# A change to a kernel

A Trainium2 kernel in raw Bass for eight cores. Each change is traced through the code before it is run; then its result is given, and at the end why.

## The inputs

From the reference program:

~~~python
kernel_name = 'mk_prb_d1_jaxref_1024_8d1682'
def setup_inputs(seed: int = 0):
    np.random.seed(seed)
    _w = jnp.asarray
    def _L0_attn_setup():
        import jax, jax.numpy as jnp
        import numpy as np
        HEADS = 16
        DIM_HEAD = 64
        SCALE = 8.0
        NUM_NULL_KV = 2
        NON_CAUSAL_PREFIX = 64
        LN_EPS = 1e-05
        def _l2norm(t):
            n = jnp.sqrt(jnp.sum(t * t, axis=-1, keepdims=True))
            return t / jnp.maximum(n, 1e-12)
        def _layer_norm(x, gamma):
            mu = jnp.mean(x, axis=-1, keepdims=True)
            var = jnp.mean((x - mu) ** 2, axis=-1, keepdims=True)
            return (x - mu) * jax.lax.rsqrt(var + LN_EPS) * gamma
        key = jax.random.key(seed)
        ks = jax.random.split(key, 6)
        b, n, dim = (2, 2048, 1024)
        inner = HEADS * DIM_HEAD
        return {'x': jax.random.normal(ks[0], (b, n, dim), jnp.float32), 'gamma': jnp.ones((dim,), jnp.float32), 'Wq': jax.random.normal(ks[1], (dim, inner), jnp.float32) * dim ** (-0.5), 'Wkv': jax.random.normal(ks[2], (dim, 2 * DIM_HEAD), jnp.float32) * dim ** (-0.5), 'q_scale': jnp.ones((DIM_HEAD,), jnp.float32), 'k_scale': jnp.ones((DIM_HEAD,), jnp.float32), 'null_kv': jax.random.normal(ks[3], (2, NUM_NULL_KV, DIM_HEAD), jnp.float32), 'Wout': jax.random.normal(ks[4], (inner, dim), jnp.float32) * inner ** (-0.5)}
    _L0_attn_in = _L0_attn_setup()
    def _L0_ffn_setup():
        import jax, jax.numpy as jnp
        import numpy as np
        EPS = 1e-05
        def _quantize(W):
            gamma = jnp.mean(jnp.abs(W))
            return jnp.clip(jnp.round(W / (gamma + EPS)), -1.0, 1.0)
        key = jax.random.key(seed)
        k_x, k_w1, k_b1, k_w2, k_b2 = jax.random.split(key, 5)
        n_embd = 1024
        d_ff = 4 * n_embd
        B, S = (4, 4096)
        bound1 = 1.0 / np.sqrt(n_embd)
        bound2 = 1.0 / np.sqrt(d_ff)
        x = jax.random.normal(k_x, (B, S, n_embd), dtype=jnp.float32)
        W1 = jax.random.uniform(k_w1, (d_ff, n_embd), jnp.float32, -bound1, bound1)
        b1 = jax.random.uniform(k_b1, (d_ff,), jnp.float32, -bound1, bound1)
        W2 = jax.random.uniform(k_w2, (n_embd, d_ff), jnp.float32, -bound2, bound2)
        b2 = jax.random.uniform(k_b2, (n_embd,), jnp.float32, -bound2, bound2)
        return {'x': x, 'W1': W1, 'b1': b1, 'W2': W2, 'b2': b2}
    _L0_ffn_in = _L0_ffn_setup()
    _d = {
        "L0_attn_x": _L0_attn_in["x"],
        "L0_attn_gamma": _L0_attn_in["gamma"],
        "L0_attn_Wq": _L0_attn_in["Wq"],
        "L0_attn_Wkv": _L0_attn_in["Wkv"],
        "L0_attn_q_scale": _L0_attn_in["q_scale"],
        "L0_attn_k_scale": _L0_attn_in["k_scale"],
        "L0_attn_null_kv": _L0_attn_in["null_kv"],
        "L0_attn_Wout": _L0_attn_in["Wout"],
        "L0_ffn_W1": _L0_ffn_in["W1"],
        "L0_ffn_b1": _L0_ffn_in["b1"],
        "L0_ffn_W2": _L0_ffn_in["W2"],
        "L0_ffn_b2": _L0_ffn_in["b2"],
    }
    _x0 = _d["L0_attn_x"]
    _d["L0_attn_x"] = jax.random.normal(jax.random.fold_in(jax.random.key(seed), 1), (8, 2048, 1024), dtype=_x0.dtype)
    del _x0
    return _d
~~~

## The kernel

This version passes the check below. Parts that the changes do not touch are left out, as marked.

~~~python
import contextlib
import numpy as np
import ml_dtypes
import concourse.bass as bass
import concourse.mybir as mybir
from concourse.bass_utils import run_bass_kernel_spmd
F32 = mybir.dt.float32
BF16 = mybir.dt.bfloat16
FP8 = mybir.dt.float8e4
F32R = mybir.dt.float32r
AF = mybir.ActivationFunctionType
ALU = mybir.AluOpType
# ... lines 13 to 16 left out
SCALE = 8.0
T, D, H, F, PRE = 2048, 1024, 16, 4096, 64
NT, ND, NF, NB, NP, BW = 16, 8, 32, 4, 8, 512
NJ = 128
def make_consts():
    t = np.arange(128)[None, :]
    kk = np.arange(128)[:, None]
    m0 = kk <= t
    m1 = m0 | ((t < PRE) & (kk < PRE))
    blk = np.zeros((128, 128), np.float32)
# ... lines 27 to 38 stand in the diff
MASKN = {}
for _s, (_b, _p, _c) in enumerate(STEPS):
# ... lines 41 to 44 left out
for _s, (_b, _p, _c) in enumerate(STEPS):
    AVS[_s + (3 if _c == 0 else 2)].append(_s)
for _l in AVS:
    _l.sort()
# ... lines 49 to 147 stand in the diff
for _u in range(NW):
    _l = 8 + _u * 48 // 10
    for _k in range(4):
        put(3, _l + _k, "w", _u, 2 * _k, 2 * _k + 2)
# ... lines 152 to 192 stand in the diff
    else:
# ... lines 194 to 242 stand in the diff
    W2r = dW2T.rearrange("(c p) d -> c p d", p=128)
    stack = contextlib.ExitStack()
    def sem(name):
        return stack.enter_context(nc.semaphore(name))
    def sb(name, shape, dtype):
        return stack.enter_context(nc.sbuf_tensor(name, shape, dtype))
    pst = contextlib.ExitStack()
    ps = pst.enter_context(nc.psum_tensor("ps", [128, 4, 512], F32))
    pav = pst.enter_context(nc.psum_tensor("pav", [128, 2, 512], F32))
# ... lines 252 to 256 left out
    QO = sb("QO", [128, ND, T], BF16)
    Wqb = sb("Wqb", [128, ND, D], BF16)
    stg = sb("stg", [128, 4, D], F32)
    atmp = sb("atmp", [128, D], BF16)
# ... lines 261 to 275 stand in the diff
    nks = sb("nks", [128, 2], F32)
    cmax = sb("cmax", [128, 1], F32)
    negC = sb("negC", [128, 1], F32)
    epsc = sb("epsc", [128, 1], F32)
    tiny = sb("tiny", [128, 1], F32)
    mv = sb("mv", [128, NB, 4, 2], F32)
    lnv = sb("lnv", [128, NB, 4], F32)
# ... lines 283 to 290 stand in the diff
    thr = sb("thr", [128, 2], F32)
# ... lines 292 to 310 stand in the diff
    r2 = contextlib.ExitStack()
    W1q = r2.enter_context(nc.sbuf_tensor("W1q", [128, ND, F], FP8))
    W2q = r2.enter_context(nc.sbuf_tensor("W2q", [128, NF, D], FP8))
    r3 = contextlib.ExitStack()
    attnT = r3.enter_context(nc.sbuf_tensor("attnT", [128, 6, 2, BW], BF16))
    khsT = r3.enter_context(nc.sbuf_tensor("khsT", [128, T], BF16))
    sq = r3.enter_context(nc.sbuf_tensor("sq", [128, 512], F32R))
    rs = r3.enter_context(nc.sbuf_tensor("rs", [128, 512], F32))
    qf = r3.enter_context(nc.sbuf_tensor("qf", [128, 2, 512], F32))
# ... lines 320 to 322 left out
    r3pad = r3.enter_context(nc.sbuf_tensor("r3pad", [128, 8, 1024], BF16))
    xw = r3.enter_context(nc.sbuf_tensor("xw", [128, 4, 512], F32))
# ... lines 325 to 337 stand in the diff
    s_s8r = sem("s_s8r")
    s_cmax = sem("s_cmax")
    s_negC = sem("s_negC")
    s_nksq = sem("s_nksq")
    s_nkmm = sem("s_nkmm")
# ... lines 343 to 352 stand in the diff
    s_wgp = sem("s_wgp")
# ... lines 354 to 359 stand in the diff
    s_mv = sem("s_mv")
    s_lnv = sem("s_lnv")
# ... lines 362 to 365 left out
    s_um = sem("s_um")
    s_sqa = sem("s_sqa")
    s_sqp = sem("s_sqp")
    s_qf = sem("s_qf")
    s_ss = sem("s_ss")
    s_uln = sem("s_uln")
    s_urs = sem("s_urs")
    s_khs = sem("s_khs")
# ... lines 374 to 381 stand in the diff
    s_avs = sem("s_avs")
    s_av = sem("s_av")
# ... lines 384 to 390 left out
    s_gmm = sem("s_gmm")
# ... lines 392 to 406 left out
    def bank(key):
        if key in WBANK:
            return pw[:, WBANK[key], :]
        if key[0] == "cm":
            return pav[:, 0, 256 * key[1]:256 * key[1] + 256]
        if key[0] == "v":
            return pav[:, 1, :]
        return ps[:, 2, :] if key[0] == "q" else ps[:, 3, :]
    def wait_mul(eng, key):
        if key[0] == "k":
            eng.wait_ge(s_khs, key[1] + 1)
        else:
            eng.wait_ge(s_qmul, NP * key[1] + key[2] + 1)
    def work_wait(pe, key):
# ... lines 421 to 438 stand in the diff
            pe.wait_ge(s_thr, 2)
    ACCB = [pav[:, 0, :], pav[:, 1, :], pw[:, 0, :], pw[:, 1, :]]
    def tensor(pe):
# ... lines 442 to 446 left out
                pe.wait_ge(s_xnT[k], 16 * b)
        def stage(s):
# ... lines 449 to 456 stand in the diff
                if g == 1:
                    pe.wait_ge(s_cen, 2)
                pe.wait_ge(s_od, 16)
                for c in range(ND):
                    if g == 0 and c < 4:
# ... lines 462 to 468 stand in the diff
                k = s[1]
                pe.wait_ge(s_id, 16)
                pe.wait_ge(s_xn, k + 1)
# ... lines 472 to 487 stand in the diff
                    work_wait(pe, s[:2])
                    pe.wait_ge(s_wkv, 2)
                    tokens_ready(B)
                for c in range(c0, c1):
                    mm = pe.matmul(bank(s[:2]), Wkk[:, c, :], xnT[:, c, B * BW:(B + 1) * BW],
# ... lines 493 to 521 left out
            elif kind == "ss":
# ... lines 523 to 525 left out
                if key in SQA:
                    pe.wait_ge(s_sqa, SQA[key] + 1)
                else:
                    pe.wait_ge(s_sqp, SQP[key] + 1)
                pe.matmul(bank(s), blkr[:], sq[:], start=True,
                          stop=True).then_inc(s_ss, 1)
# ... lines 532 to 539 stand in the diff
                if c0 == 0:
                    work_wait(pe, s[:2])
                    pe.wait_ge(s_wout, 16)
                    pe.wait_ge(s_oT[i % 4], 16 * (i // 4 + 1))
                for c in range(c0, c1):
                    mm = pe.matmul(bank(s[:2]), QO[:, c, i * 128:(i + 1) * 128], Wqb[:, c, hh * 512:hh * 512 + 512],
                                   start=(c == 0), stop=(c == ND - 1))
                if c1 == ND:
                    mm.then_inc(s_w, 1)
        def scores(st):
            b, p, c = STEPS[st]
            j0 = max(0, c - 4 * b) * 128
            if c == 0:
                pe.wait_ge(s_qmul, NP * b + p + 1)
# ... lines 554 to 561 stand in the diff
        def values(st):
            b, p, c = STEPS[st]
            pr = b * NP + p
            r = max(0, c - 4 * b)
            if c == 0:
                pe.wait_ge(s_v, b + 1)
# ... lines 568 to 575 stand in the diff
                    pe.wait_ge(s_mask, MASKN[st])
                for hh in range(2):
                    mm = pe.matmul(pav[:, hh, qt * 65:qt * 65 + 65],
                                   attnT[:, st % 6, hh, qt * 128:(qt + 1) * 128], vones[:, c, :],
# ... lines 580 to 594 stand in the diff
        for sl in range(NS + LAG):
            if sl < NS:
# ... lines 597 to 602 left out
        for g in range(NB):
            for fc in range(NF):
# ... lines 605 to 612 left out
                mm.then_inc(s_mm1, 1)
            for jj in range(4):
                for hh in range(2):
                    i = g * 4 + jj
# ... lines 617 to 623 stand in the diff
                        pe.wait_ge(s_y, n - 3)
                    if n >= NW:
                        pe.wait_ge(s_oT[jj], 16 * NB)
# ... lines 627 to 629 left out
                    for fc in range(NF):
# ... lines 631 to 634 left out
                        mm = pe.matmul(ACCB[n % 4], h_sb[:, fc, jj * 128:(jj + 1) * 128],
                                       W2q[:, fc, hh * 512:hh * 512 + 512], start=(fc == 0 and n < NW),
                                       stop=(fc == NF - 1))
                    mm.then_inc(s_acc, 1)
# ... lines 639 to 665 stand in the diff
            slot = u % 4
            ve.wait_ge(s_stg[slot], 16 * (u // 4 + 1))
# ... lines 668 to 696 left out
        def stage(s):
# ... lines 698 to 710 left out
            elif kind == "ln3":
# ... lines 712 to 727 left out
                ve.tensor_scalar(xnbf[:, k, :], xr_sb[:, k, :], rstd[:, B, k:k + 1], nmr[:, B, k:k + 1], ALU.mult,
                                 ALU.add).then_inc(s_xn, 1)
# ... lines 730 to 747 stand in the diff
                ve.tensor_copy(vones[:, 4 * B:4 * B + 4, 0:64],
# ... lines 749 to 763 stand in the diff
                                            ALU.mult, ALU.mult).then_inc(s_khs, 1)
                else:
                    b, p = key[1], key[2]
                    ve.tensor_tensor(QO[:, p, b * BW:(b + 1) * BW], src, rs[:],
                                     ALU.mult).then_inc(s_qmul, 1)
# ... lines 769 to 779 left out
                ve.tensor_scalar(thr[:], bank(("g2",))[:, 0:2], 0.5 / (F * D), 0.5 * Q_EPS, ALU.mult,
                                 ALU.add).then_inc(s_thr, 1)
                ve.tensor_scalar(nthr[:], bank(("g2",))[:, 0:2], -0.5 / (F * D), -0.5 * Q_EPS, ALU.mult,
                                 ALU.add).then_inc(s_thr, 1)
# ... lines 784 to 807 left out
        for n in range(2 * NT):
            i, hh = divmod(n, 2)
# ... lines 810 to 812 left out
            ve.tensor_tensor(stg[:, i % 4, hh * 512:hh * 512 + 512], ACCB[n % 4],
# ... lines 814 to 824 stand in the diff
            if kind == "ln2":
                B = s[1]
                if B == 0:
                    k = s[2]
                    ac.wait_ge(s_mv, k + 1)
                    ac.activation(lnv[:, 0, k:k + 1], mv[:, 0, k, 1:2], AF.Ln, bias=epsc[:, 0:1]).then_inc(s_lnv, 1)
# ... lines 831 to 837 left out
            elif kind == "nk":
# ... lines 839 to 841 left out
                ac.activation(nkr[:], nkl[:], AF.Exp, scale=-0.5).then_inc(s_nkr, 1)
            elif kind == "xt":
                k = s[1]
                ac.wait_ge(s_xt, k + 1)
                ac.activation(xnT[:, :, k * 128:(k + 1) * 128], psb[:, k, :].rearrange("p (c t) -> p c t", c=ND),
# ... lines 847 to 883 stand in the diff
            ac.activation(attnT[:, st % 6, :, j0:512], ps[:, 2 * (st % 2):2 * (st % 2) + 2, 0:512 - j0], AF.Exp,
                          bias=negC[:, 0:1]).then_inc(s_exp, 1)
        for s in PREL:
            stage(s)
        ac.wait_ge(s_negC, 1)
# ... lines 889 to 895 left out
        for g in range(NB):
            for fc in range(NF):
# ... lines 898 to 904 left out
                if g == 0 and fc == 24:
                    for j in range(4):
                        ac.wait_ge(s_oT[j], 16 * NB)
                if g > 0 and fc == 0:
# ... lines 909 to 918 stand in the diff
        gp.tensor_copy(Wvb[:], wkv32[:, :, 64:128]).then_inc(s_wkv, 1)
        def stage(s):
            kind = s[0]
# ... lines 922 to 954 stand in the diff
            if st in MASKN:
                b, p, c = STEPS[st]
                j0 = (c - 4 * b) * 128
# ... lines 958 to 963 left out
        gp.dma_start(out=b2_sb[:], in_=db2.broadcast_to([128, D])).then_inc(s_b2, 16)
        gp.wait_ge(s_b2, 16)
        for i in range(NT):
            gp.wait_ge(s_xf[i % 4], 16 * (i // 4 + 1))
            gp.tensor_tensor(stg[:, i % 4, :], stg[:, i % 4, :], b2_sb[:], ALU.add).then_inc(s_xb, 1)
# ... lines 969 to 978 stand in the diff
            nload[0] += 1
            if u >= NJ:
                return
            if u >= 4:
                sy.wait_ge(s_wfree, u - 3)
# ... lines 984 to 986 left out
        def stage(s):
# ... lines 988 to 997 left out
            elif kind == "xld":
                B = s[1]
# ... lines 1000 to 1021 left out
        for sl in range(NS + LAG):
            for s in SCHED[sl]:
                stage(s)
            for st in AVS[sl]:
                pr = pair_end(st)
# ... lines 1027 to 1033 stand in the diff
                        sy.dma_start_transpose(QO[:, :, i * 128:(i + 1) * 128], o_sb[:, k, :]).then_inc(s_oT[k], 16)
        for _ in range(NJ - NJA):
            load()
        sy.wait_ge(s_wfree, NJ)
# ... lines 1038 to 1076 left out
def kernel(L0_attn_x, L0_attn_gamma, L0_attn_Wq, L0_attn_Wkv, L0_attn_q_scale,
           L0_attn_k_scale, L0_attn_null_kv, L0_attn_Wout, L0_ffn_W1, L0_ffn_b1,
           L0_ffn_W2, L0_ffn_b2):
    def arr(a):
        return np.ascontiguousarray(a, dtype=np.float32)
    x = arr(np.asarray(L0_attn_x))
# ... lines 1083 to 1109 stand in the diff
~~~

## The check

Each version is built for the chip and then run in the instruction-level simulator with its race detector on. The run must end, and the outputs must be finite and agree with the reference within bounds. A version can fail by a data race, a semaphore race, a deadlock, NaN or inf, wrong values, a read of memory that it has not written, or a refusal by the build. The simulator fills memory that was never written with NaN and refuses most reads of bytes that still belong to an earlier tile.

## Change 1, to the kernel above

~~~diff
--- before.py
+++ after.py
@@ -27,12 +27,9 @@
     blk[0:64, 0:64] = 1.0
     blk[64:128, 64:128] = 1.0
     return {
-        "c_mask": np.stack([m0, m1], 1).astype(ml_dtypes.bfloat16),
-        "c_ones_d": np.full((128, 128), 1.0 / D, ml_dtypes.bfloat16),
-        "c_ones_f": np.ones((128, 128), np.float32),
-        "c_blk": blk,
         "c_ident": np.eye(128).astype(ml_dtypes.bfloat16),
-    }
+        "c_od_mask": np.concatenate([np.full((128, 128), 1.0 / D), m0, m1], 1).astype(ml_dtypes.bfloat16),
+    }, blk
 STEPS = [(b, p, c) for b in range(NB) for p in range(NP) for c in range(4 * b + 4)]
 NS = len(STEPS)
 FIRST = [STEPS.index((b, 0, 0)) for b in range(NB)] + [NS]
@@ -49,99 +46,87 @@
 def pair_end(st):
     b, p, c = STEPS[st]
     return b * NP + p if c == 4 * b + 3 else None
-NGROUP = [[(0, 2), (2, 4), (4, 6), (6, 8)], [(0, 2), (2, 4), (4, 6), (6, 8)], [(0, 2), (2, 4), (4, 8)], [(0, 8)]]
-NULLS = [(b, g) for b in range(NB) for g in range(len(NGROUP[b]))]
-NIDX = {key: n for n, key in enumerate(NULLS)}
-NCUM = [sum(len(NGROUP[a]) for a in range(b + 1)) for b in range(NB)]
-def null_of(b, p):
-    for g, (p0, p1) in enumerate(NGROUP[b]):
-        if p0 <= p < p1:
-            return NIDX[b, g]
 PREL = [("ln1", 0, 0), ("ln2", 0, 0), ("ln1", 0, 1), ("ln2", 0, 1), ("ln3", 0, 0), ("xt", 0), ("ln1", 0, 2),
         ("ln2", 0, 2), ("ln3", 0, 1), ("xt", 1), ("ln1", 0, 3), ("ln2", 0, 3), ("ln3", 0, 2), ("xt", 2),
-        ("ln3", 0, 3), ("wga", 0), ("wga", 1), ("wgp", 0, 2), ("wga", 2), ("xt", 3), ("wga", 3), ("wgp", 0, 3),
-        ("s8",), ("nk",), ("k", 0, 0, 8), ("cm", 0), ("sq", ("k", 0)), ("cen", 0), ("ss", ("k", 0)), ("rs", ("k", 0)),
-        ("mul", ("k", 0)), ("q", 0, 0, 0, 8), ("sq", ("q", 0, 0)), ("cen", 1), ("v", 0, 0), ("v", 0, 1),
-        ("ss", ("q", 0, 0)), ("rs", ("q", 0, 0)), ("mul", ("q", 0, 0)), ("nulls",),
-        ("q", 0, 1, 0, 4), ("wgp", 1, 0), ("wgp", 1, 1), ("wgp", 1, 2), ("wgp", 1, 3), ("xld", 1)]
+        ("s8",), ("nk",), ("ln3", 0, 3), ("xt", 3), ("wga", 0), ("wga", 1), ("wgp", 0, 2), ("wga", 2), ("wga", 3),
+        ("wgp", 0, 3), ("k", 0, 0, 8), ("sq", ("k", 0)), ("cm", 0), ("cen", 0), ("ss", ("k", 0)), ("ln", ("k", 0)),
+        ("ex", ("k", 0)), ("q", 0, 0, 0, 8), ("sq", ("q", 0, 0)), ("mul", ("k", 0)), ("v", 0, 0), ("v", 0, 1),
+        ("ss", ("q", 0, 0)), ("ln", ("q", 0, 0)), ("ex", ("q", 0, 0)), ("cen", 1), ("mul", ("q", 0, 0)),
+        ("v", 0, 2), ("v", 0, 3), ("q", 0, 1, 0, 8), ("nulls",), ("vev", 0), ("qf", ("q", 0, 1)),
+        ("sq", ("q", 0, 1))]
+PREL += [("wgp", g, j) for g in (1, 2, 3) for j in range(4)] + [("xld", 1)]
 SCHED = [[] for _ in range(NS + LAG)]
+SLOT = {s: -1 for s in PREL}
 def put(b, l, *stage):
     SCHED[FIRST[b] + l].append(stage)
+    SLOT[stage] = FIRST[b] + l
+EARLY = [("k", 0), ("k", 1), ("q", 1, 0)] + [("q", 0, p) for p in range(NP)]
+DIRECT = [("k", 0), ("q", 0, 0)]
 def put_chunk(b, l, key, parts):
     for k in range(parts):
         put(b, l + k, *key, k * 8 // parts, (k + 1) * 8 // parts)
     l += parts
-    if key[1] > 0:
-        put(b, l - 1, "qf", key)
-        l += 1
-    put(b, l - 1, "sq", key)
-    put(b, l, "ss", key)
-    put(b, l, "rs", key)
-    put(b, l + 1, "mul", key)
+    put(b, l, "qf", key)
+    if key in EARLY:
+        put(b, l, "sq", key)
+        put(b, l + 2, "ss", key)
+        put(b, l + 2, "ln", key)
+        put(b, l + 3, "ex", key)
+        put(b, l + 4, "mul", key)
+    else:
+        put(b, l + 1, "sq", key)
+        put(b, l + 3, "ss", key)
+        put(b, l + 4, "ln", key)
+        put(b, l + 5, "ex", key)
+        put(b, l + 6, "mul", key)
 def put_values(b, l, B):
     for k in range(4):
         put(b, l + k // 2, "v", B, k)
     put(b, l + 2, "vev", B)
-def put_null(b, l, B, g):
-    put(b, l, "null", B, g)
-    put(b, l + 1, "nexp", B, g)
 def put_ln(b, l, B, d):
     for k in range(4):
         put(b, l + d * k, "ln1", B, k)
     put(b, l + 4 * d, "ln2", B)
     for k in range(4):
         put(b, l + 4 * d + 1 + d * k, "ln3", B, k)
-put(0, 0, "q", 0, 1, 4, 8)
-put(0, 0, "sq", ("q", 0, 1))
-put(0, 0, "v", 0, 2)
-put(0, 0, "v", 0, 3)
-put(0, 0, "vev", 0)
-put(0, 0, "cm", 1)
-put(0, 0, "cen", 2)
-put(0, 1, "ss", ("q", 0, 1))
-put(0, 1, "rs", ("q", 0, 1))
+put(0, 0, "ss", ("q", 0, 1))
+put(0, 0, "ln", ("q", 0, 1))
+put(0, 1, "ex", ("q", 0, 1))
 put(0, 2, "mul", ("q", 0, 1))
-put(0, 2, "cen", 3)
-put_null(0, 3, 0, 0)
-for _g in (2, 3):
-    for _k in range(4):
-        put(0, 1 + 8 * (_g - 2) + _k, "wgp", _g, _k)
-    put(0, 5 + 8 * (_g - 2), "cm", _g)
-    put(0, 6 + 8 * (_g - 2), "cen", 2 * _g)
-    put(0, 8 + 8 * (_g - 2), "cen", 2 * _g + 1)
-for _p in range(2, NP):
-    put_chunk(0, 4 * _p - 6, ("q", 0, _p), 2)
-    if _p % 2 == 1:
-        put_null(0, 4 * _p - 2, 0, _p // 2)
-put_ln(0, 3, 1, 1)
-put(0, 13, "xld", 2)
-put_values(0, 21, 1)
-put_chunk(0, 24, ("k", 1), 2)
-put_chunk(0, 27, ("q", 1, 0), 2)
-put_chunk(1, 0, ("q", 1, 1), 2)
-put_null(1, 4, 1, 0)
-for _p in range(2, NP):
-    put_chunk(1, 6 * _p - 7, ("q", 1, _p), 4)
-    if _p % 2 == 1:
-        put_null(1, 6 * _p - 1, 1, _p // 2)
+for _g, _l in ((1, -1), (2, 2), (3, 6)):
+    if _g == 1:
+        PREL += [("cm", 1), ("cmc", 1), ("cen", 2)]
+        put(0, 1, "cen", 3)
+    else:
+        put(0, _l, "cm", _g)
+        put(0, _l + 1, "cmc", _g)
+        put(0, _l + 2, "cen", 2 * _g)
+        put(0, _l + 4, "cen", 2 * _g + 1)
+for _p, _l in zip(range(2, NP), (0, 4, 8, 11, 14, 18)):
+    put_chunk(0, _l, ("q", 0, _p), 2)
+put_ln(0, 5, 1, 1)
+put(0, 15, "xld", 2)
+put_chunk(0, 21, ("k", 1), 2)
+put_chunk(0, 24, ("q", 1, 0), 2)
+put_chunk(0, 28, ("q", 1, 1), 2)
+put_values(0, 30, 1)
 put_ln(1, 2, 2, 3)
 put(1, 28, "xld", 3)
-put_values(1, 41, 2)
-put_chunk(1, 44, ("k", 2), 4)
-put_chunk(1, 50, ("q", 2, 0), 4)
-put_chunk(1, 56, ("q", 2, 1), 4)
-put_null(2, 0, 2, 0)
+for _p in range(2, NP):
+    put_chunk(1, 6 * _p - 10, ("q", 1, _p), 4)
+put_chunk(1, 38, ("k", 2), 4)
+put_chunk(1, 44, ("q", 2, 0), 4)
+put_chunk(1, 50, ("q", 2, 1), 4)
+put_values(1, 55, 2)
 put_ln(2, 2, 3, 3)
-for _p in range(2, NP):
-    put_chunk(2, 6 * _p - 11, ("q", 2, _p), 4)
-put_null(2, 14, 2, 1)
-put_null(2, 38, 2, 2)
+put_chunk(1, 57, ("q", 2, 2), 4)
+for _p in range(3, NP):
+    put_chunk(2, 6 * _p - 18, ("q", 2, _p), 4)
 for _p in range(NP):
-    put_chunk(2, 37 + 6 * _p, ("q", 3, _p), 4)
-put(2, 85, "wold")
-put_chunk(2, 85, ("k", 3), 4)
-put_values(2, 91, 3)
-put_null(2, 94, 3, 0)
+    put_chunk(2, 30 + 6 * _p, ("q", 3, _p), 4)
+put(2, 77, "wold")
+put_chunk(2, 78, ("k", 3), 4)
+put_values(2, 86, 3)
 NW = 24
 for _u in range(4):
     put(3, 0, "wx", _u)
@@ -152,41 +137,42 @@
     put(3, _l + 4, "wadd", _u)
     put(3, _l + 5, "wst", _u)
     if _u + 4 < NW:
-        put(3, _l + 9, "wx", _u + 4)
+        put(3, _l + 14, "wx", _u + 4)
 def jobs(b, pairs, locs):
     for p in pairs:
         for l in locs:
             put(b, p * (4 * b + 4) + l, "job")
-jobs(0, range(3, NP), (2,))
-jobs(0, range(5, NP), (3,))
-jobs(1, range(NP), (2, 3, 4, 5))
-jobs(2, range(4), (2, 3, 4, 6, 7, 8))
-put(2, 48, "g1")
-put(2, 49, "g2")
-put(2, 50, "g3")
-jobs(2, range(4, NP), (3, 5, 7, 9))
-jobs(3, range(NP), (2, 4, 7, 10, 12))
+jobs(0, range(4, NP), (2,))
+jobs(1, range(6), (2, 3, 4, 5))
+jobs(1, range(6, NP), (2, 4, 5))
+jobs(2, range(6), (2, 4, 6, 7, 9))
+put(2, 68, "g1")
+put(2, 69, "g2")
+put(2, 71, "g3")
+jobs(2, range(6, NP), (2, 4, 6, 8, 10))
+jobs(3, range(NP), (2, 5, 8, 11))
 ORDER = list(PREL)
 for _s in range(NS + LAG):
     ORDER += SCHED[_s]
-POS = {s: i for i, s in enumerate(ORDER) if s[0] != "job"}
 NJA = sum(1 for s in ORDER if s[0] == "job")
 assert 96 <= NJA <= NJ
 UNITS = [s[1] for s in ORDER if s[0] == "ss"]
 UIDX = {key: n for n, key in enumerate(UNITS)}
 NU = len(UNITS)
-assert [s[1] for s in ORDER if s[0] == "sq"] == [s[1] for s in ORDER if s[0] == "rs"] == UNITS
-assert [s[1] for s in ORDER if s[0] == "mul"] == UNITS
+for _k in ("sq", "ln", "ex", "mul"):
+    assert [s[1] for s in ORDER if s[0] == _k] == UNITS
 assert [s[:-2] for s in ORDER if s[0] in ("k", "q") and s[-1] == 8] == UNITS
-SQP = {key: n for n, key in enumerate(k for k in UNITS if k[1] > 0)}
-SQA = {key: n for n, key in enumerate(k for k in UNITS if k[1] == 0)}
+COPIES = [s[1] for s in ORDER if s[0] == "qf"]
+QF = {key: n for n, key in enumerate(COPIES)}
+SQA = {key: n for n, key in enumerate(k for k in UNITS if k in EARLY)}
+SQP = {key: n for n, key in enumerate(k for k in UNITS if k not in EARLY)}
 WGP = {s[1:]: n for n, s in enumerate(s for s in ORDER if s[0] == "wgp")}
 OWNB = {("cm", 0), ("cm", 1), ("v", 0), ("q", 0, 0), ("ss", ("q", 0, 0))}
-RELEASE = {"null": "nexp", "g2": "g3", "w": "wadd", "v": "vev"}
 WBANK, WPREV = {}, {}
 _last = [None, None]
+_free = [-9, -9]
 for _s in ORDER:
-    if _s[0] in ("null", "g2", "cm", "ss"):
+    if _s[0] in ("g2", "cm", "ss"):
         _key = _s
     elif _s[0] in ("k", "q", "w", "v"):
         _key = _s[:3] if _s[0] == "q" else _s[:2]
@@ -194,49 +180,37 @@
         continue
     if _key in WBANK or _key in OWNB:
         continue
-    def _free(i):
-        k = _last[i]
-        if k is None:
-            return -1
-        if k[0] in ("k", "q"):
-            return POS["mul" if k in SQA else "qf", k]
-        if k[0] == "ss":
-            return POS["rs", k[1]]
-        if k[0] == "cm":
-            return POS["cen", 2 * k[1] + 1]
-        return POS[(RELEASE[k[0]],) + k[1:]]
-    _i = min((0, 1), key=_free)
-    assert _free(_i) < POS[_s], (_key, _last)
+    _i = 0 if _free[0] <= _free[1] else 1
+    assert _free[_i] <= SLOT[_s], (_key, _last)
     WBANK[_key], WPREV[_key] = _i, _last[_i]
     _last[_i] = _key
+    if _key[0] in ("k", "q"):
+        _free[_i] = SLOT["mul" if _key in DIRECT else "qf", _key]
+    elif _key[0] == "ss":
+        _free[_i] = SLOT["ln", _key[1]]
+    else:
+        _free[_i] = SLOT[({"cm": "cmc", "g2": "g3", "w": "wadd", "v": "vev"}[_key[0]],) + _key[1:]]
 def build_program():
     nc = bass.Bass("TRN2", target_bir_lowering=False)
     def din(name, shape):
         return nc.dram_tensor(name, shape, F32, kind="ExternalInput").ap()
     dx = din("x", [T, D])
-    dgamma = din("gamma", [128, ND])
-    dWq = din("Wq", [D, D])
-    dWkv = din("Wkv", [D, 128])
-    dqs2 = din("q_scale", [128, 1])
-    dks2 = din("k_scale", [128, 1])
-    dqsr = din("q_scale_row", [1, 64])
-    dksr = din("k_scale_row", [1, 64])
-    dnk = din("null_k", [128, 2])
-    dvn = din("null_v", [32, H, 65])
+    dWq = din("Wq", [4, 128, ND, 256])
+    dWkv = din("Wkv", [128, ND, 128])
+    dcfr = din("c_fr", [128, 260])
+    dcfp = din("c_fp", [128, 168])
+    dvn = din("null_v", [128, 4, 65])
     dWout = din("Wout", [D, D])
     dW1T = din("W1T", [D, F])
-    db1 = din("b1", [128, NF])
     dW2T = din("W2T", [F, D])
     db2 = din("b2", [1, D])
     dY = nc.dram_tensor("y", [T, D], F32, kind="ExternalOutput").ap()
     dcon = {}
-    for n, a in make_consts().items():
+    for n, a in make_consts()[0].items():
         dt = BF16 if a.dtype == ml_dtypes.bfloat16 else F32
         dcon[n] = nc.dram_tensor(n, list(a.shape), dt, kind="ExternalInput").ap()
     xr = dx.rearrange("(i p) d -> i p d", p=128)
     yr = dY.rearrange("(i p) d -> i p d", p=128)
-    Wqr = dWq.rearrange("(c p) e -> p c e", p=128)
-    Wkvr = dWkv.rearrange("(c p) e -> p c e", p=128)
     Woutr = dWout.rearrange("(c p) e -> p c e", p=128)
     ypr = nc.dram_tensor("ypart", [T, D], F32).ap().rearrange("(i p) d -> i p d", p=128)
     W1r = dW1T.rearrange("(c p) (q f) -> q c p f", p=128, q=4)
@@ -261,15 +235,14 @@
     Wkk = sb("Wkk", [128, ND, 128], BF16)
     Wvb = sb("Wvb", [128, ND, 64], BF16)
     blkr = sb("blkr", [128, 128], F32R)
-    mask = sb("mask", [128, 2, 128], BF16)
-    ones_d = sb("ones_d", [128, 128], BF16)
-    ones_f = sb("ones_f", [128, 128], F32)
-    b1_sb = sb("b1_sb", [128, NF], F32)
-    gam = sb("gam", [128, ND], F32)
-    qs2 = sb("qs2", [128, 1], F32)
-    ks2 = sb("ks2", [128, 1], F32)
+    od_mask = sb("od_mask", [128, 384], BF16)
+    ones_d = od_mask[:, 0:128]
+    mask = od_mask[:, 128:384].rearrange("p (m t) -> p m t", m=2)
+    cfp = sb("cfp", [128, 168], F32)
+    gam = cfp[:, 0:ND]
+    b1_sb = cfp[:, ND:ND + NF]
+    ones_f = cfp[:, 40:168]
     s8col = sb("s8col", [128, 1], F32)
-    nk = sb("nk", [128, 2], F32)
     nksq = sb("nksq", [128, 2], F32)
     nkl = sb("nkl", [128, 2], F32)
     nkr = sb("nkr", [128, 2], F32)
@@ -283,8 +256,8 @@
     rstd = sb("rstd", [128, NB, 4], F32)
     nmr = sb("nmr", [128, NB, 4], F32)
     bst = sb("bst", [128, 4, 2, 6], F32)
-    nexpT = sb("nexpT", [128, 2, BW], BF16)
-    nkst = sb("nkst", [128, 288], BF16)
+    cms = sb("cms", [128, 256], F32)
+    nkz = sb("nkz", [128, 640], BF16)
     rec = sb("rec", [128, 2, 4], F32)
     pabs = sb("pabs", [128, 64], F32)
     gcol = sb("gcol", [128, 2], F32)
@@ -292,19 +265,22 @@
     nthr = sb("nthr", [128, 2], F32)
     r1 = contextlib.ExitStack()
     vones = r1.enter_context(nc.sbuf_tensor("vones", [128, NT, 65], BF16))
-    vn = r1.enter_context(nc.sbuf_tensor("vn", [128, H, 65], BF16))
+    vn = r1.enter_context(nc.sbuf_tensor("vn", [128, 4, 65], BF16))
     r1.close()
     r1 = contextlib.ExitStack()
     b2_sb = r1.enter_context(nc.sbuf_tensor("b2_sb", [128, D], F32))
-    r1pad = r1.enter_context(nc.sbuf_tensor("r1pad", [128, 32], BF16))
     r2 = contextlib.ExitStack()
     wq32 = r2.enter_context(nc.sbuf_tensor("wq32", [128, ND, D], F32))
     xr_sb = r2.enter_context(nc.sbuf_tensor("xr_sb", [128, 4, D], F32))
     xnbf = r2.enter_context(nc.sbuf_tensor("xnbf", [128, 4, D], BF16))
-    qsr = r2.enter_context(nc.sbuf_tensor("qsr", [128, 64], F32))
-    ksr = r2.enter_context(nc.sbuf_tensor("ksr", [128, 64], F32))
+    cfr = r2.enter_context(nc.sbuf_tensor("cfr", [128, 260], F32))
+    blk = cfr[:, 0:128]
+    qsr = cfr[:, 128:192]
+    ksr = cfr[:, 192:256]
+    qs2 = cfr[:, 256:257]
+    ks2 = cfr[:, 257:258]
+    nk = cfr[:, 258:260]
     s8r = r2.enter_context(nc.sbuf_tensor("s8r", [128, 64], F32))
-    blk = r2.enter_context(nc.sbuf_tensor("blk", [128, 128], F32))
     ident = r2.enter_context(nc.sbuf_tensor("ident", [128, 128], BF16))
     wkv32 = r2.enter_context(nc.sbuf_tensor("wkv32", [128, ND, 128], F32))
     r2.close()
@@ -325,13 +301,10 @@
     r3.close()
     r3 = contextlib.ExitStack()
     h_sb = r3.enter_context(nc.sbuf_tensor("h_sb", [128, NF, BW], BF16))
-    s_const = sem("s_const")
-    s_rows = sem("s_rows")
     s_wkvl = sem("s_wkvl")
     s_wkv = sem("s_wkv")
-    s_early = sem("s_early")
-    s_gam = sem("s_gam")
-    s_vnz = sem("s_vnz")
+    s_cfr = sem("s_cfr")
+    s_cfp = sem("s_cfp")
     s_vn = sem("s_vn")
     s_set = sem("s_set")
     s_s8 = sem("s_s8")
@@ -343,10 +316,9 @@
     s_nkl = sem("s_nkl")
     s_nkr = sem("s_nkr")
     s_nks = sem("s_nks")
-    s_nkst = sem("s_nkst")
+    s_nkz = sem("s_nkz")
     s_id = sem("s_id")
     s_od = sem("s_od")
-    s_blk = sem("s_blk")
     s_blkr = sem("s_blkr")
     s_wq = [sem(f"s_wq{g}") for g in range(4)]
     s_wga = sem("s_wga")
@@ -354,6 +326,7 @@
     s_xt = sem("s_xt")
     s_xe = sem("s_xe")
     s_cm = sem("s_cm")
+    s_cmc = sem("s_cmc")
     s_cen = sem("s_cen")
     s_x = [sem(f"s_x{k}") for k in range(4)]
     s_bn = sem("s_bn")
@@ -374,8 +347,6 @@
     s_qmul = sem("s_qmul")
     s_vmm = sem("s_vmm")
     s_v = sem("s_v")
-    s_nsc = sem("s_nsc")
-    s_nexp = sem("s_nexp")
     s_score = sem("s_score")
     s_exp = sem("s_exp")
     s_mask = sem("s_mask")
@@ -421,18 +392,16 @@
         last = WPREV.get(key)
         if last is None:
             return
-        if last[0] == "null":
-            pe.wait_ge(s_nexp, NIDX[last[1:]] + 1)
-        elif last in SQP:
-            pe.wait_ge(s_qf, SQP[last] + 1)
-        elif last in SQA:
+        if last in QF:
+            pe.wait_ge(s_qf, QF[last] + 1)
+        elif last[0] in ("k", "q"):
             wait_mul(pe, last)
         elif last[0] == "ss":
             pe.wait_ge(s_uln, UIDX[last[1]] + 1)
         elif last[0] == "v":
             pe.wait_ge(s_v, last[1] + 1)
         elif last[0] == "cm":
-            pe.wait_ge(s_cen, 2 * last[1] + 2)
+            pe.wait_ge(s_cmc, last[1])
         elif last[0] == "w":
             pe.wait_ge(s_wadd, last[1] + 1)
         else:
@@ -449,8 +418,8 @@
             kind = s[0]
             if kind == "nk":
                 pe.wait_ge(s_nksq, 1)
-                pe.wait_ge(s_blk, 16)
-                pe.matmul(pav[:, 1, 508:510], blk[:], nksq[:], start=True, stop=True).then_inc(s_nkmm, 1)
+                pe.wait_ge(s_cfr, 16)
+                pe.matmul(pav[:, 1, 508:510], blk, nksq[:], start=True, stop=True).then_inc(s_nkmm, 1)
             elif kind == "cm":
                 g = s[1]
                 work_wait(pe, s)
@@ -462,7 +431,7 @@
                         pe.wait_ge(s_wga, c + 1)
                     elif c % 2 == 0:
                         pe.wait_ge(s_wgp, WGP[g, c // 2] + 1)
-                    mm = pe.matmul(bank(s)[:, 0:256], ones_d[:], Wqb[:, c, g * 256:g * 256 + 256],
+                    mm = pe.matmul(bank(s)[:, 0:256], ones_d, Wqb[:, c, g * 256:g * 256 + 256],
                                    start=(c == 0), stop=(c == ND - 1))
                 mm.then_inc(s_cm, 1)
             elif kind == "xt":
@@ -472,16 +441,6 @@
                 for c in range(ND):
                     tr = pe.transpose(psb[:, k, c * 128:(c + 1) * 128], xnbf[:, k, c * 128:(c + 1) * 128], ident[:])
                 tr.then_inc(s_xt, 1)
-            elif kind == "null":
-                b, g = s[1], s[2]
-                p0, p1 = NGROUP[b][g]
-                work_wait(pe, s)
-                pe.wait_ge(s_nkst, 2)
-                pe.wait_ge(s_qmul, NP * b + p1)
-                for p in range(p0, p1):
-                    mm = pe.matmul(bank(s)[0:32, :], nkst[:, 32 * p:32 * p + 32], QO[:, p, b * BW:(b + 1) * BW],
-                                   start=(p == p0), stop=(p == p1 - 1))
-                mm.then_inc(s_nsc, 1)
             elif kind == "k":
                 B, c0, c1 = s[1], s[2], s[3]
                 if c0 == 0:
@@ -532,8 +491,8 @@
             elif kind == "g2":
                 work_wait(pe, s)
                 pe.wait_ge(s_gcol, 2)
-                pe.wait_ge(s_const, 16 * 3)
-                pe.matmul(bank(s)[:, 0:2], ones_f[:], gcol[:], start=True, stop=True).then_inc(s_gmm, 1)
+                pe.wait_ge(s_cfp, 16)
+                pe.matmul(bank(s)[:, 0:2], ones_f, gcol[:], start=True, stop=True).then_inc(s_gmm, 1)
             elif kind == "w":
                 u, c0, c1 = s[1], s[2], s[3]
                 i, hh = divmod(u, 2)
@@ -554,8 +513,19 @@
                 pe.wait_ge(s_khs, b + 1)
             if st >= 2:
                 pe.wait_ge(s_exp, st - 1)
+            o = 0
+            if c == 4 * b + 3:
+                o = 128
+                if st == 3:
+                    pe.wait_ge(s_nkz, 1)
+                for qt in range(4):
+                    for hh in range(2):
+                        pe.matmul(ps[:, 2 * (st % 2) + hh, 0:128],
+                                  nkz[64 * hh:64 * hh + 64, qt * 128:(qt + 1) * 128],
+                                  QO[64 * hh:64 * hh + 64, p, b * BW + qt * 128:b * BW + (qt + 1) * 128],
+                                  start=(qt == 0), stop=(qt == 3))
             for hh in range(2):
-                mm = pe.matmul(ps[:, 2 * (st % 2) + hh, 0:512 - j0],
+                mm = pe.matmul(ps[:, 2 * (st % 2) + hh, o:o + 512 - j0],
                                khsT[64 * hh:64 * hh + 64, c * 128:(c + 1) * 128],
                                QO[64 * hh:64 * hh + 64, p, b * BW + j0:(b + 1) * BW], start=True, stop=True)
             mm.then_inc(s_score, 1)
@@ -568,8 +538,8 @@
                 if pr > 0:
                     pe.wait_ge(s_evac, pr)
                 else:
-                    pe.wait_ge(s_cen, 4)
-                    pe.wait_ge(s_nkl, 1)
+                    pe.wait_ge(s_cmc, 1)
+                    pe.wait_ge(s_cen, 2)
             pe.wait_ge(s_exp, st + 1)
             for qt in range(3, r - 1, -1):
                 if qt == r and st in MASKN:
@@ -580,15 +550,12 @@
                                    start=(c == 0 and qt == 3), stop=False, skip_group_check=True)
             mm.then_inc(s_avs, 1)
             if pair_end(st) is not None:
-                n = null_of(b, p)
-                pe.wait_ge(s_nexp, n + 1)
                 if pr == 0:
                     pe.wait_ge(s_vn, 16)
-                    pe.wait_ge(s_set, 3)
                 for qt in range(4):
                     for hh in range(2):
-                        mm = pe.matmul(pav[:, hh, qt * 65:qt * 65 + 65], nexpT[:, n % 2, qt * 128:(qt + 1) * 128],
-                                       vn[:, 2 * p + hh, :], start=False, stop=True, skip_group_check=True)
+                        mm = pe.matmul(pav[:, hh, qt * 65:qt * 65 + 65], attnT[:, st % 6, hh, 256:384],
+                                       vn[:, qt, :], start=False, stop=True, skip_group_check=True)
                 mm.then_inc(s_av, 1)
         for s in PREL:
             stage(s)
@@ -617,7 +584,6 @@
                     n = 2 * i + hh
                     if n == 0:
                         pe.wait_ge(s_evac, NB * NP)
-                        pe.wait_ge(s_nexp, len(NULLS))
                         pe.wait_ge(s_thr, 2)
                         pe.wait_ge(s_wadd, NW)
                     if n >= 4:
@@ -639,27 +605,22 @@
     def vector(ve):
         ve.memset(epsc[:], LN_EPS).then_inc(s_set, 1)
         ve.memset(tiny[:], TINY).then_inc(s_set, 1)
-        ve.memset(nexpT[:], 0.0).then_inc(s_set, 1)
         ve.memset(vones[:, :, 64:65], 1.0).then_inc(s_set, 1)
-        ve.memset(nkst[:], 0.0).then_inc(s_set, 1)
+        ve.memset(nkz[:], 0.0).then_inc(s_set, 1)
         njob = [0]
         def nulls():
-            ve.wait_ge(s_rows, 32)
-            ve.scalar_tensor_tensor(s8r[:], qsr[:], SCALE, ksr[:], ALU.mult, ALU.mult).then_inc(s_s8r, 1)
+            ve.scalar_tensor_tensor(s8r[:], qsr, SCALE, ksr, ALU.mult, ALU.mult).then_inc(s_s8r, 1)
             ve.wait_ge(s_s8r, 1)
             ve.reduce_max(cmax[:], s8r[:], axis=AX.X, apply_absolute_value=True).then_inc(s_cmax, 1)
             ve.wait_ge(s_cmax, 1)
             ve.tensor_scalar(negC[:], cmax[:], -1.0, None, ALU.mult).then_inc(s_negC, 1)
             ve.wait_ge(s_nkr, 1)
             ve.wait_ge(s_s8, 1)
-            ve.scalar_tensor_tensor(nks[:], nk[:], s8col[:, 0:1], nkr[:], ALU.mult, ALU.mult).then_inc(s_nks, 1)
+            ve.scalar_tensor_tensor(nks[:], nk, s8col[:, 0:1], nkr[:], ALU.mult, ALU.mult).then_inc(s_nks, 1)
             ve.wait_ge(s_nks, 1)
-            ve.wait_ge(s_set, 5)
-            win = nkst[:].rearrange("k (g s) -> k g s", s=36)
-            for hh in range(2):
-                r0 = 64 * hh
-                ve.tensor_copy(win[r0:r0 + 64, :, 2 * hh:2 * hh + 2],
-                               nks[r0:r0 + 64, :].unsqueeze(1).broadcast_to([64, 8, 2])).then_inc(s_nkst, 1)
+            ve.wait_ge(s_set, 4)
+            ve.tensor_copy(nkz[:].rearrange("k (g s) -> k g s", s=160)[:, :, 0:2],
+                           nks[:].unsqueeze(1).broadcast_to([128, 4, 2])).then_inc(s_nkz, 1)
         def job():
             u = njob[0]
             njob[0] += 1
@@ -730,18 +691,28 @@
             elif kind == "nulls":
                 nulls()
             elif kind == "s8":
-                ve.wait_ge(s_early, 16 * 3)
-                ve.scalar_tensor_tensor(s8col[:], qs2[:], SCALE, ks2[:], ALU.mult, ALU.mult).then_inc(s_s8, 1)
-                ve.wait_ge(s_blk, 16)
-                ve.tensor_copy(blkr[:], blk[:]).then_inc(s_blkr, 1)
+                ve.wait_ge(s_cfr, 16)
+                ve.scalar_tensor_tensor(s8col[:], qs2, SCALE, ks2, ALU.mult, ALU.mult).then_inc(s_s8, 1)
+                ve.tensor_copy(blkr[:], blk).then_inc(s_blkr, 1)
             elif kind == "nk":
-                ve.tensor_tensor(nksq[:], nk[:], nk[:], ALU.mult).then_inc(s_nksq, 1)
+                ve.tensor_tensor(nksq[:], nk, nk, ALU.mult).then_inc(s_nksq, 1)
+            elif kind == "cmc":
+                g = s[1]
+                ve.wait_ge(s_cm, g + 1)
+                if g > 1:
+                    ve.wait_ge(s_cen, 2 * g)
+                ve.tensor_copy(cms[:], bank(("cm", g))[:, 0:256]).then_inc(s_cmc, 1)
             elif kind == "cen":
                 p = s[1]
-                ve.wait_ge(s_cm, p // 2 + 1)
+                if p < 2:
+                    ve.wait_ge(s_cm, 1)
+                    m = bank(("cm", 0))
+                else:
+                    ve.wait_ge(s_cmc, p // 2)
+                    m = cms[:]
                 w = Wqb[:, :, p * 128:(p + 1) * 128]
-                m = bank(("cm", p // 2))[:, 128 * (p % 2):128 * (p % 2) + 128]
-                ve.tensor_tensor(w, w, m.unsqueeze(1).broadcast_to([128, ND, 128]), ALU.subtract).then_inc(s_cen, 1)
+                ve.tensor_tensor(w, w, m[:, 128 * (p % 2):128 * (p % 2) + 128].unsqueeze(1).broadcast_to(
+                    [128, ND, 128]), ALU.subtract).then_inc(s_cen, 1)
             elif kind == "vev":
                 B = s[1]
                 ve.wait_ge(s_vmm, B + 1)
@@ -749,15 +720,16 @@
                                bank(("v", B))[:, 0:256].rearrange("p (k e) -> p k e", k=4)).then_inc(s_v, 1)
             elif kind == "qf":
                 key = s[1]
+                n = QF[key]
                 ve.wait_ge(s_um, UIDX[key] + 1)
-                if SQP[key] >= 2:
-                    wait_mul(ve, UNITS[UIDX[key] - 2])
-                ve.tensor_copy(qf[:, SQP[key] % 2, :], bank(key)).then_inc(s_qf, 1)
-            elif kind == "mul" and (s[1] in SQA or s[1][0] == "k"):
+                if n >= 2:
+                    wait_mul(ve, COPIES[n - 2])
+                ve.tensor_copy(qf[:, n % 2, :], bank(key)).then_inc(s_qf, 1)
+            elif kind == "mul" and (s[1] in EARLY or s[1][0] == "k"):
                 key = s[1]
                 u = UIDX[key]
                 ve.wait_ge(s_urs, u + 1)
-                src = bank(key) if key in SQA else qf[:, SQP[key] % 2, :]
+                src = bank(key) if key in DIRECT else qf[:, QF[key] % 2, :]
                 if key[0] == "k":
                     ve.wait_ge(s_s8, 1)
                     ve.scalar_tensor_tensor(khsT[:, key[1] * BW:(key[1] + 1) * BW], src, s8col[:, 0:1], rs[:],
@@ -814,11 +786,9 @@
                              stg[:, i % 4, hh * 512:hh * 512 + 512], ALU.add).then_inc(s_y, 1)
     def scalar(ac):
         ac.dma_start(out=ident[:], in_=dcon["c_ident"]).then_inc(s_id, 16)
-        ac.dma_start(out=gam[:], in_=dgamma).then_inc(s_gam, 16)
-        ac.dma_start(out=ones_d[:], in_=dcon["c_ones_d"]).then_inc(s_od, 16)
-        ac.dma_start(out=blk[:], in_=dcon["c_blk"]).then_inc(s_blk, 16)
-        for t, src in ((qs2, dqs2), (ks2, dks2), (nk, dnk)):
-            ac.dma_start(out=t[:], in_=src).then_inc(s_early, 16)
+        ac.dma_start(out=cfp[:], in_=dcfp).then_inc(s_cfp, 16)
+        ac.dma_start(out=cfr[:], in_=dcfr).then_inc(s_cfr, 16)
+        ac.dma_start(out=od_mask[:], in_=dcon["c_od_mask"]).then_inc(s_od, 16)
         ac.wait_ge(s_set, 2)
         def stage(s):
             kind = s[0]
@@ -847,37 +817,34 @@
                               AF.Copy).then_inc(s_xe, 1)
             elif kind == "wga":
                 c = s[1]
-                ac.wait_ge(s_gam, 16)
+                ac.wait_ge(s_cfp, 16)
                 ac.wait_ge(s_wq[0], 16)
                 ac.mul(Wqb[:, c, 0:256], wq32[:, c, 0:256], gam[:, c:c + 1]).then_inc(s_wga, 1)
             elif kind == "sq" and s[1] in SQA:
-                u = UIDX[s[1]]
-                ac.wait_ge(s_um, u + 1)
+                key = s[1]
+                u = UIDX[key]
+                if key in DIRECT:
+                    ac.wait_ge(s_um, u + 1)
+                    src = bank(key)
+                else:
+                    ac.wait_ge(s_qf, QF[key] + 1)
+                    src = qf[:, QF[key] % 2, :]
                 if u > 0:
                     ac.wait_ge(s_ss, u)
-                ac.activation(sq[:], bank(s[1]), AF.Square).then_inc(s_sqa, 1)
-            elif kind == "rs":
+                ac.activation(sq[:], src, AF.Square).then_inc(s_sqa, 1)
+            elif kind == "ln":
                 u = UIDX[s[1]]
                 ac.wait_ge(s_ss, u + 1)
                 if u > 0:
                     wait_mul(ac, UNITS[u - 1])
                 ac.activation(rs[:], bank(("ss", s[1])), AF.Ln, bias=tiny[:, 0:1]).then_inc(s_uln, 1)
+            elif kind == "ex":
+                u = UIDX[s[1]]
                 ac.wait_ge(s_uln, u + 1)
                 ac.activation(rs[:], rs[:], AF.Exp, scale=-0.5).then_inc(s_urs, 1)
-            elif kind == "nexp":
-                b, g = s[1], s[2]
-                n = NIDX[b, g]
-                ac.wait_ge(s_nsc, n + 1)
-                ac.wait_ge(s_set, 3)
-                ac.wait_ge(s_negC, 1)
-                if n >= 2:
-                    b2, g2 = NULLS[n - 2]
-                    ac.wait_ge(s_av, NP * b2 + NGROUP[b2][g2][1])
-                ac.activation(nexpT[0:32, n % 2, :], bank(("null", b, g))[0:32, :], AF.Exp,
-                              bias=negC[0:32, 0:1]).then_inc(s_nexp, 1)
         def exps(st):
             b, p, c = STEPS[st]
-            j0 = max(0, c - 4 * b) * 128
+            j0 = min(256, max(0, c - 4 * b) * 128)
             ac.wait_ge(s_score, st + 1)
             if st >= 6:
                 ac.wait_ge(s_avs, st - 5)
@@ -909,10 +876,6 @@
                     ac.wait_ge(s_acc, 8 * g)
                 ac.activation(h_sb[:, fc, :], ps[:, k % 4, :], AF.Relu, bias=b1_sb[:, fc:fc + 1]).then_inc(s_h, 1)
     def gpsimd(gp):
-        gp.wait_ge(s_x[1], 16)
-        gp.dma_start(out=qsr[:], in_=dqsr.broadcast_to([128, 64])).then_inc(s_rows, 16)
-        gp.dma_start(out=ksr[:], in_=dksr.broadcast_to([128, 64])).then_inc(s_rows, 16)
-        gp.memset(vn[:], 0.0).then_inc(s_vnz, 1)
         gp.wait_ge(s_wkvl, 16)
         gp.tensor_copy(Wkk[:].rearrange("p c (e d) -> p c e d", e=2),
                        wkv32[:, :, 0:64].unsqueeze(2).broadcast_to([128, ND, 2, 64])).then_inc(s_wkv, 1)
@@ -922,33 +885,30 @@
             if kind == "wgp":
                 g, j = s[1], s[2]
                 if WGP[g, j] == 0:
-                    gp.wait_ge(s_gam, 16)
+                    gp.wait_ge(s_cfp, 16)
                 gp.wait_ge(s_wq[g], 16)
                 gp.tensor_tensor(Wqb[:, 2 * j:2 * j + 2, g * 256:g * 256 + 256],
                                  wq32[:, 2 * j:2 * j + 2, g * 256:g * 256 + 256],
                                  gam[:, 2 * j:2 * j + 2].unsqueeze(2).broadcast_to([128, 2, 256]),
                                  ALU.mult).then_inc(s_wgp, 1)
                 if (g, j) == (0, 3):
-                    for t, src in ((mask, dcon["c_mask"]), (ones_f, dcon["c_ones_f"]), (b1_sb, db1)):
-                        gp.dma_start(out=t[:], in_=src).then_inc(s_const, 16)
-                    gp.wait_ge(s_vnz, 1)
-                    gp.dma_start(out=vn[0:32, :, :], in_=dvn).then_inc(s_vn, 16)
+                    gp.dma_start(out=vn[:], in_=dvn).then_inc(s_vn, 16)
             elif kind == "sq" and s[1] in SQP:
-                u, n = UIDX[s[1]], SQP[s[1]]
+                u, n = UIDX[s[1]], QF[s[1]]
                 gp.wait_ge(s_qf, n + 1)
                 gp.wait_ge(s_ss, u)
                 gp.tensor_tensor(sq[:], qf[:, n % 2, :], qf[:, n % 2, :], ALU.mult).then_inc(s_sqp, 1)
             elif kind == "mul" and s[1] in SQP and s[1][0] == "q":
                 b, p = s[1][1], s[1][2]
                 gp.wait_ge(s_urs, UIDX[s[1]] + 1)
-                gp.tensor_tensor(QO[:, p, b * BW:(b + 1) * BW], qf[:, SQP[s[1]] % 2, :], rs[:],
+                gp.tensor_tensor(QO[:, p, b * BW:(b + 1) * BW], qf[:, QF[s[1]] % 2, :], rs[:],
                                  ALU.mult).then_inc(s_qmul, 1)
             elif kind == "wold":
                 gp.wait_ge(s_um, NU - 1)
                 gp.dma_start(out=Wqb[:], in_=Woutr).then_inc(s_wout, 16)
         for s in PREL:
             stage(s)
-        gp.wait_ge(s_const, 16 * 3)
+        gp.wait_ge(s_od, 16)
         for st in range(NS):
             for s in SCHED[st]:
                 stage(s)
@@ -969,10 +929,9 @@
     def sync(sy):
         for k in range(4):
             sy.dma_start(out=xr_sb[:, k, :], in_=xr[k]).then_inc(s_x[k], 16)
-        sy.dma_start(out=wkv32[:], in_=Wkvr).then_inc(s_wkvl, 16)
+        sy.dma_start(out=wkv32[:], in_=dWkv).then_inc(s_wkvl, 16)
         for g in range(4):
-            sy.dma_start(out=wq32[:, :, g * 256:g * 256 + 256],
-                         in_=Wqr[:, :, g * 256:g * 256 + 256]).then_inc(s_wq[g], 16)
+            sy.dma_start(out=wq32[:, :, g * 256:g * 256 + 256], in_=dWq[g]).then_inc(s_wq[g], 16)
         nload = [0]
         def load():
             u = nload[0]
@@ -1027,7 +986,6 @@
                 if pr is not None and pr % NP == NP - 1:
                     b = pr // NP
                     sy.wait_ge(s_score, FIRST[b + 1])
-                    sy.wait_ge(s_nsc, NCUM[b])
                     sy.wait_ge(s_evac, pr + 1)
                     for k in range(4):
                         i = 4 * b + k
@@ -1083,27 +1041,27 @@
     B = x.shape[0]
     nc = _get_prog()
     qs, ks, nkv = arr(L0_attn_q_scale), arr(L0_attn_k_scale), arr(L0_attn_null_kv)
-    null_v = np.zeros((32, H, 65), np.float32)
-    for h in range(H):
-        null_v[2 * h:2 * h + 2, h, 0:64] = nkv[1]
-        null_v[2 * h:2 * h + 2, h, 64] = 1.0
+    null_v = np.zeros((128, 4, 65), np.float32)
+    for t in range(4):
+        null_v[32 * t:32 * t + 2, t, 0:64] = nkv[1]
+        null_v[32 * t:32 * t + 2, t, 64] = 1.0
+    consts, blk = make_consts()
+    nk = np.concatenate([nkv[0].T, nkv[0].T], axis=0)
     shared = {
-        "gamma": arr(arr(L0_attn_gamma).reshape(ND, 128).T),
-        "Wq": arr(L0_attn_Wq),
-        "Wkv": arr(L0_attn_Wkv),
-        "q_scale": arr(np.concatenate([qs, qs]).reshape(128, 1)),
-        "k_scale": arr(np.concatenate([ks, ks]).reshape(128, 1)),
-        "q_scale_row": arr(qs.reshape(1, 64)),
-        "k_scale_row": arr(ks.reshape(1, 64)),
-        "null_k": arr(np.concatenate([nkv[0].T, nkv[0].T], axis=0)),
+        "Wq": arr(arr(L0_attn_Wq).reshape(ND, 128, 4, 256).transpose(2, 1, 0, 3)),
+        "Wkv": arr(arr(L0_attn_Wkv).reshape(ND, 128, 128).transpose(1, 0, 2)),
+        "c_fr": arr(np.concatenate([blk, np.tile(qs, (128, 1)), np.tile(ks, (128, 1)),
+                                   np.concatenate([qs, qs]).reshape(128, 1),
+                                   np.concatenate([ks, ks]).reshape(128, 1), nk], axis=1)),
+        "c_fp": arr(np.concatenate([arr(L0_attn_gamma).reshape(ND, 128).T, arr(L0_ffn_b1).reshape(NF, 128).T,
+                                   np.ones((128, 128), np.float32)], axis=1)),
         "null_v": null_v,
         "Wout": arr(L0_attn_Wout),
         "W1T": arr(arr(L0_ffn_W1).T),
-        "b1": arr(arr(L0_ffn_b1).reshape(NF, 128).T),
         "W2T": arr(arr(L0_ffn_W2).T),
         "b2": arr(arr(L0_ffn_b2).reshape(1, D)),
     }
-    shared.update(make_consts())
+    shared.update(consts)
     in_maps = [dict(shared, x=np.ascontiguousarray(x[b])) for b in range(B)]
     res = run_bass_kernel_spmd(nc, in_maps, core_ids=list(range(B)))
     return np.stack([r["y"] for r in res.results], axis=0)
~~~

### Trace

1. Hunks in order.
 - Constants are merged: `od_mask`, `cfp` and `cfr` replace nine small tensors, with semaphores `s_od`, `s_cfp` and `s_cfr`.
 - The stage schedule is rewritten. Null stages go, "rs" splits into "ln" and "ex", and "cmc" is added with buffer `cms`. The `jobs` and g1/g2/g3 slots move.
 - The work-bank assignment now uses `SLOT`.
 - Null keys move into the last score step of each pair through `nkz`. `vn` becomes [128, 4, 65].
 - The `vector` memsets drop from five to four.
 - `qf`, `sq` and `mul` are keyed on EARLY/DIRECT/QF.
 - Weight DMAs use host-rearranged layouts, and the waits on `s_nsc`, `s_nexp`, `s_rows` and `s_const` are removed.

2. Null scores. Does each window of `nkz` hit its own rows? `nkz` has groups of 160 with columns 0:2 filled, so the filled columns start at 0, 160, 320 and 480. Window qt is 128qt..128qt+127, which places them at local columns 0, 32, 64 and 96. The four matmuls accumulate in `ps[:, bank, 0:128]` with `start=(qt == 0)`, so rows 32qt and 32qt+1 receive block qt and the other rows add zero. The main matmul writes 128:256 of the same bank with start=True. The Trainium skill's PSUM page says this clears bits, not data, so the finished null sums survive. Each hh keeps its own bank, so two row tiles never share one.

3. Exp and values. At c = 4b+3, `j0 = min(256, 384)` = 256, so `attnT[..., 256:512]` receives 256 columns: nulls in 256:384, the diagonal block in 384:512. Values read qt=3 at 384:512 and the nulls at 256:384 against `vn[:, qt, :]`, which is nonzero only on rows 32qt and 32qt+1. At c = 4b+2, j0 is 256 as before. The arithmetic is right.

4. Who writes `nkz` and `vn` first? `ve.memset(nkz[:], 0.0)` is the fourth `s_set` increment, and `nulls` waits `s_set` 4 before the copy. PE waits `s_nkz` at st == 3, the first diagonal step. `vn` is loaded whole, all 128 partitions, by a GpSimd DMA that casts, and PE waits `s_vn` 16. The vones column is covered, because `vev` follows `nulls` on the same queue after the `s_set` wait, and PE waits `s_v`.

5. Merged constants. `s8` on ve waits `s_cfr` before `nk` and `nulls` on the same queue. PE's "nk" waits `s_cfr`. `gam` readers wait `s_cfp` on ac and gp. `mask` is covered by gp's `s_od` wait and `ones_f` by `s_cfp` in g2. The old wait for b1 stood in lines left out; ac has itself waited `s_cfp`.

6. Overlays. `wq32`, `xr_sb`, `xnbf`, `cfr`, `s8r`, `ident` and `wkv32` take 32768+16384+8192+1040+256+256+4096 = 62992 bytes, under the 65536 of `W1q` plus `W2q`. `b2_sb`, 4096 bytes, covers vones plus vn, 2080+520. The first job is at slot 18, after `cmc` 3 at slot 7, which is behind every `wgp`. No overlap comes early.

7. Rotation of `qf` in block 0. qf slots for q02..q07, k1, q10, q11 are 2, 6, 10, 13, 16, 20, 23, 26, 30, and the muls fall at 6, 10, 14, 17, 20, 24, 27, 30, 36. Each copy waits for the mul two back: 13 needs q03 at 10, 16 needs q04 at 14, 23 needs q06 at 20, 30 needs k1 at 27. All are earlier on the queue. `ln` waits the previous mul: 15 after 14, 18 after 17, 28 after 27. Scores need q0p by slot 4p: 24 against 28 for p = 7. In block 1, q12 ends at 12, needed at 16. These order correctly.

8. `cms`. cmc 2 waits `s_cen` 4 and cen 3 sits at slot 1, before cmc 2 at slot 3. cmc 3 at slot 7 waits `s_cen` 6, and cen 5 is at slot 6. `pav` bank 0 is freed by `s_cmc` 1 and `s_cen` 2, both produced in PREL. Bank reuse at equal slots (`<=`) follows ORDER for the writer, and the releasing stages checked wait only on earlier work.

9. Jobs against g1. How many tiles are scanned before g1? Each of W1 and W2 has 4096·1024 elements and a `stg` slot holds 128·1024, giving 32 tiles per matrix and 64 in all. This matches `pabs` [128, 64] and NJ = 128 (64 absolute sums, then 64 quantisations).
 Before the change: block 0 gives 5+3 = 8, block 1 gives 32, block 2 pairs 0..3 give 24, total 64, the last at block slot 36+8 = 44. g1 stood at 48.
 After: block 0 `range(4, NP)` gives 4. Block 1 gives 6·4 + 2·3 = 30. Block 2 pairs 0..4 give 25. Pair 5 lies at 60 + (2, 4, 6, 7, 9) = 62, 64, 66, 67, 69. g1 is `put(2, 68, "g1")`. At slot 68 the count is 4+30+25+4 = 63. The 64th job, u = 63, comes at slot 69, after g1.

10. Which engine runs g1? The g1 body is in left-out lines. The gp stage kinds are printed (wgp, sq, mul, wold) and hold no g1. The vector body has an eleven-line gap just before the `thr` writes of g3, where `gcol` from `pabs` would belong. `job()` with its `njob` counter is also in `vector`. So g1 and job 63 share one in-order queue, g1 in front.
 The VectorE page warns that a read after a write on that engine needs a semaphore, so g1's read of `pabs` should sit behind a wait for all 64 jobs. That count would come only from job 63, queued behind the wait: the vector engine waits on itself, PE's `pe.wait_ge(s_gcol, 2)` never passes, and everything stalls. If g1 has no such wait, it reads `pabs` column 63 before it is written, which is NaN. Either way it fails; the exact wait is not printed.

11. Could anything lift the count? `jobs` is the only producer of "job" before NS ends, and `for _ in range(NJ - NJA)` comes after all slots; NJA = 4+30+40+32 = 106, within the assert of 96..128. Nothing asserts that 64 jobs precede g1. Slot 69 lists its job before g2, and 71 (g3) would have been in time, so only g1 is one slot early.

12. Weighing. The null rework, overlays and rotations hold. The fault at g1 is certain by schedule on every run: 63 jobs ahead of a reduction over 64. The expected form is a hang of the vector queue at its own wait; a read of unwritten `pabs` is the second possibility. Forecast: deadlock.

Verdict before the run: it deadlocks (chance of passing: 8 in 100).

### Result

The version deadlocked.

~~~text
DeadlockException: Deadlock detected!
simulate(): machine quiescent with 5 timeline(s) still parked — deadlock:
  Core 0: DVE waits for an instruction of its own.
  Core 0: DVE is stuck at I-8369 (EventSemaphore, just before kernel.py:748): s_wfree (Sem170) is 63 and must be >= 64. DVE I-8373 (TensorReduce, kernel.py:630) would add 1, but comes 4 instructions after this wait, on the same engine; 64 more instructions would add to it.
  Core 0: SP is stuck at I-11073 (EventSemaphore, just before kernel.py:945): s_wfree (Sem170) is 63 and must be >= 64. DVE I-8373 (TensorReduce, kernel.py:630) would add 1, but comes 4 instructions after I-8369, where DVE is stuck; 64 more instructions would add to it.
  Core 0: PE is stuck at I-3034 (EventSemaphore, just before kernel.py:495): s_gcol (Sem172) is 0 and must be >= 2. DVE I-8370 (TensorReduce, kernel.py:748) would add 1, but comes 1 instruction after I-8369, where DVE is stuck; 1 more instruction would add to it.
  Core 0: PL is stuck at I-10747 (EventSemaphore, just before kernel.py:921): s_exp (Sem156) is 166 and must be >= 167. ACT I-9686 (Activation, kernel.py:851) would add 1, but comes 2 instructions after I-9684, where ACT is stuck; 153 more instructions would add to it.
  Core 0: ACT is stuck at I-9684 (EventSemaphore, just before kernel.py:851): s_score (Sem155) is 166 and must be >= 167. PE I-3048 (Matmult, kernel.py:528) would add 1, but comes 14 instructions after I-3034, where PE is stuck; 153 more instructions would add to it.
~~~

## Trying a fix

Steps 9 and 10 found this fault. DVE is stuck in g1, with s_wfree (Sem170) at 63 and 64 needed; its own TensorReduce I-8373, job 63, comes 4 instructions later. The repair puts g1 behind that job, in slot 69, and g2 one slot later.

~~~diff
--- before.py
+++ after.py
@@ -147,6 +147,6 @@
 jobs(1, range(6, NP), (2, 4, 5))
 jobs(2, range(6), (2, 4, 6, 7, 9))
-put(2, 68, "g1")
-put(2, 69, "g2")
+put(2, 69, "g1")
+put(2, 70, "g2")
 put(2, 71, "g3")
 jobs(2, range(6, NP), (2, 4, 6, 8, 10))
~~~

The 64th job is appended to slot 69 before g1, so all 64 increments precede the wait. At slot 70, g2 can take the work bank that q(3, 5)'s sum of squares freed at slot 68; g3 stays at 71, before the first quantising job at 74. The remaining risk is a second fault in slots after 69, which the run never reached; their rotations recount cleanly, so a pass is likely. Chance of passing: 87 in 100.

The patched version passed the check.

The run confirms the cause: moving only g1 and g2 cures the hang, adds no wait and gives up no part of the change; the patched version was not run on a chip. "slots after 69, which the run never reached" is false. PL runs a slot's stages before its mask, and its wait for `s_exp` 167 belongs to step 166, so it was in block 2's slot 70.

## Why change 1 failed

A wait cannot be met by a later instruction of the same in-order engine. That rule, shown by the message and the code, decides the case. The kernel before the change was protected by its slots: 8+32+24 = 64 jobs stood ahead of g1, the last at slot 44 of block 2, with g1 at 48.

A chip should hang too (not run): the Trainium skill's TensorE page calls the VectorE queue strict FIFO.

The trace in hindsight. The forecast was right. Step 9 decided it, with its count of 63.

Step 10 rested on left-out lines. It placed g1 on the vector engine from a gap and inferred a wait for all 64 jobs. The message confirms both, and settles its alternative of an unwaited read of `pabs` column 63: the wait exists.

Step 1 is false in "replace nine small tensors": `od_mask` takes 2, `cfp` 3 and `cfr` 6, which is 11. Nothing later used that number.

Step 4 calls st == 3 "the first diagonal step". It is the first step with c = 4b+3; steps 0 to 2, with c >= 4b, lie on the diagonal too. The `s_nkz` wait is still in the right place.

Step 5 is false in "The old wait for b1 stood in lines left out". b1 was counted by `s_const`, whose definition the change removes, so no left-out line can wait on it; its two waits, in PE's g2 and in `gpsimd`, are printed in the diff. The step's conclusion stands, since ac waits `s_cfp`.

NJA = 106 and the 62992 bytes recount correctly. The trace named no second fault, and the patched version's pass agrees with that.

To carry over. When a schedule edit moves producer jobs and a consumer on the same in-order engine, count the producers placed ahead of the consumer and compare that with the total its wait needs.
